# A change to a kernel

A Trainium2 kernel in raw Bass. Each change is traced through the code before it is run; then its result is given, and at the end why.

## The inputs

The reference program's inputs, by name, type and shape:

~~~text
L0_attn_inputs: float32 [32, 256, 128]
L0_attn_Wq: float32 [128, 64]
L0_attn_Wk: float32 [128, 64]
L0_attn_Wg1: float32 [128, 16]
L0_attn_Wg2: float32 [16, 64]
L0_attn_Wv: float32 [128, 128]
L0_attn_Wg: float32 [128, 128]
L0_attn_bg: float32 [128]
L0_attn_Wo: float32 [128, 128]
L0_ffn_router_w: float32 [8, 128]
L0_ffn_w1: float32 [8, 128, 256]
L0_ffn_w2: float32 [8, 256, 128]
~~~

## The kernel

This version passes the check below. Parts that the changes do not touch are left out, as marked.

~~~python
from contextlib import ExitStack
import concourse.bass as bass
from concourse import mybir
ALU = mybir.AluOpType
ACT = mybir.ActivationFunctionType
AX_X = mybir.AxisListType.X
F32 = mybir.dt.float32
F16 = mybir.dt.float16
U32 = mybir.dt.uint32
P = 128
TILES = 4
TOK = TILES * P
HEADS, DK, DV = 16, 4, 8
KW = HEADS * DK
SW = HEADS * DK * DV
EXPERTS = 8
FH = 2
GATE_NORM = 16.0
EPS = 1e-5
CQ, CK, CG, CR, CV, CO, CW = 0, 64, 128, 192, 200, 328, 456
def gla_moe_kernel(nc, x, Wq, Wk, Wg1, Wg2, Wv, Wg, bg, Wo, router_w, w1, w2, out):
    blocks = x.shape[0] * x.shape[1] // TOK
    assert blocks % 2 == 0 and blocks >= 6
    xb = x.rearrange("(n s) (c p) d -> n p (s c) d", s=2, p=P)
    ob = out.rearrange("(n s) (c p) d -> n p (s c) d", s=2, p=P)
    with ExitStack() as ctx:
        def sb(name, shape, dt=F32):
            return ctx.enter_context(nc.sbuf_tensor(name, shape, dt))
        def sem(name):
            return ctx.enter_context(nc.semaphore(name))
        def ps(name):
            return ctx.enter_context(nc.psum_tensor(name, [P, 512], F32))
        h_ps = [ps(f"h_ps{i}") for i in range(2)]
        y_ps = [ps(f"y_ps{i}") for i in range(2)]
        proj_ps = ps("proj_ps")
        state_ps = [ps(f"state_ps{i}") for i in range(2)]
        turn_ps = ps("turn_ps")
# ... lines 38 to 45 left out
        vmean = sb("vmean", [P, HEADS])
        bg_row, ones_row, bias = sb("bg_row", [1, P]), sb("ones_row", [1, P]), sb("bias", [P, P])
        ident, tri, first_half = sb("ident", [P, P]), sb("tri", [P, P]), sb("first_half", [P, P])
        second_half, last_row, decay_sum = sb("second_half", [P, P]), sb("last_row", [P, P]), sb("decay_sum", [P, P])
        expert_no = sb("expert_no", [P, TILES, EXPERTS])
        minus_half = sb("minus_half", [P, TILES * HEADS])
        x_in = [sb(f"x_in{i}", [P, TILES, P]) for i in range(2)]
        x_res = [sb(f"x_res{i}", [P, TILES, P]) for i in range(2)]
        y_out = [sb(f"y_out{i}", [P, TILES, P]) for i in range(2)]
        acc = [sb(f"acc{i}", [P, TILES, P]) for i in range(2)]
        attn = [sb(f"attn{i}", [P, TOK]) for i in range(2)]
# ... lines 57 to 65 stand in the diff
        xn = sb("xn", [P, TILES, P])
        kg_neg, kg_exp, kg_ln, log_g = (sb(n, [P, TILES, KW]) for n in ("kg_neg", "kg_exp", "kg_ln", "log_g"))
        e_pos, e_neg = sb("e_pos", [P, TILES, KW]), sb("e_neg", [P, TILES, KW])
        top, top_no = sb("top", [P, TILES, 8]), sb("top_no", [P, TILES, 8], U32)
        top_nof, gap, gap_t = sb("top_nof", [P, TILES, 8]), sb("gap", [P, TILES]), sb("gap_t", [P, TILES])
        p1, p2 = sb("p1", [P, TILES]), sb("p2", [P, TILES])
        pick1, pick2 = sb("pick1", [P, TILES, EXPERTS]), sb("pick2", [P, TILES, EXPERTS])
        kv = [sb(f"kv{i}", [P, SW]) for i in range(4)]
        carry = [sb(f"carry{i}", [P, SW]) for i in range(2)]
# ... lines 75 to 81 stand in the diff
        sil_t, fin1, fin2 = (sb(n, [P, TOK]) for n in ("sil_t", "fin1", "fin2"))
        h_act = [sb(f"h_act{i}", [P, TOK]) for i in range(2)]
        h_hi = [sb(f"h_hi{i}", [P, TOK], F16) for i in range(4)]
# ... lines 85 to 91 stand in the diff
        ln_step, rstd_done, xn_done = sem("ln_step"), sem("rstd_done"), sem("xn_done")
        xt_turned, xt_hi_done, xt_lo_done = sem("xt_turned"), sem("xt_hi_done"), sem("xt_lo_done")
        proj_done, proj_copied = sem("proj_done"), sem("proj_copied")
# ... lines 95 to 126 stand in the diff
            sp.dma_start(x_in[0][:, :, :], xb[0]).then_inc(x_loaded[0], 16)
            for dst, src in ((wall[:, CQ:CQ + KW], Wq), (wall[:, CK:CK + KW], Wk), (wall[:, CV:CV + P], Wv),
                             (wall[:, CO:CO + P], Wg), (wg1_in[:, :], Wg1), (wg2_in[:, :], Wg2),
                             (router_in[:, :], router_w), (wo[:, :], Wo),
                             (bg_row[:, :], bg.rearrange("(a n) -> a n", a=1))):
# ... lines 132 to 159 stand in the diff
            made = 0
            for m, v in ((ident, 0.0), (tri, 1.0), (first_half, 1.0), (second_half, 1.0), (last_row, 1.0),
                         (carry[0], 0.0), (carry[1], 0.0), (minus_half, -0.5)):
                pool.memset(m[:, :], v).then_inc(consts, 1)
                made += 1
            for e in range(EXPERTS):
# ... lines 166 to 168 left out
            for m, op, base, rows, cols, fill in (
                    (ident, ALU.not_equal, 0, 1, -1, 1.0),
                    (tri, ALU.is_ge, 0, -1, 1, 0.0),
                    (first_half, ALU.is_ge, P // 2 - 1, -1, 0, 0.0),
                    (second_half, ALU.is_ge, -(P // 2), 1, 0, 0.0),
# ... lines 174 to 227 stand in the diff
                for f in range(FH):
# ... lines 229 to 300 stand in the diff
            dve.tensor_reduce(vmean[:, :], wall[:, CV:CV + P].rearrange("p (h v) -> p h v", v=DV), AX_X,
                              ALU.add).then_inc(wprep, 1)
            dve.tensor_scalar(wall[:, CK:CK + KW], wall[:, CK:CK + KW], DK ** -0.5, None, ALU.mult).then_inc(wprep, 1)
            dve.wait_ge(wprep_pe, 1)
            dve.tensor_copy(wg1_t[:, :], turn_ps[0:16, 0:P]).then_inc(wprep, 1)
            dve.tensor_copy(wall[:, CR:CR + EXPERTS], turn_ps[:, P:P + EXPERTS]).then_inc(wprep, 1)
            dve.tensor_copy(bias[:, :], turn_ps[:, 2 * P:3 * P]).then_inc(wprep, 1)
            dve.wait_ge(wprep, 5)
            vv = wall[:, CV:CV + P].rearrange("p (h v) -> p h v", v=DV)
            dve.scalar_tensor_tensor(out=vv, in0=vmean[:, :].rearrange("p (h a) -> p h a", a=1).broadcast_to([P, HEADS, DV]),
                                     scalar=-1.0 / DV, in1=vv, op0=ALU.mult, op1=ALU.add).then_inc(wprep, 1)
# ... lines 312 to 327 left out
            def layer_norm(n, half, par):
                wait(dve, x_loaded[par], 16 * (half + 1))
                wait(dve, ln_step, 3 * n - 1)
                wait(dve, xn_done, n)
                wait(dve, rstd_done, n)
                for j in range(TILES):
                    i = dve.bn_stats(stats[:, j, :], x_in[par][:, j, :])
                i.then_inc(ln_step, 1)
                wait(dve, ln_step, 3 * n + 1)
                dve.sem_inc(dve_past, 1)
                for j in range(TILES):
                    i = dve.bn_aggr(moments[:, j, :], stats[:, j, :])
                i.then_inc(ln_step, 1)
                wait(dve, ln_step, 3 * n + 2)
                dve.tensor_scalar(var_eps[:, :], moments[:, :, 1], EPS, None, ALU.add).then_inc(ln_step, 1)
            def normalise(n, half, par):
                wait(dve, rstd_done, n + 1)
                wait(dve, xt_turned, n)
                for j in range(TILES):
                    i = dve.tensor_scalar(xn[:, j, :], x_in[par][:, j, :], moments[:, j, 0:1], rstd[:, j:j + 1],
                                          ALU.subtract, ALU.mult)
                i.then_inc(xn_done, 1)
            def x_low(n, par):
                wait(dve, xt_hi_done, n + 1)
                dve.tensor_tensor(xt_lo[par][:, :], turn_ps[:, :], xt_hi[par][:, :], ALU.subtract).then_inc(xt_lo_done, 1)
            def router(n, par):
# ... lines 354 to 378 left out
                for pick, pk in ((pick1, p1), (pick2, p2)):
                    i = dve.tensor_tensor(pick[:, :, :], pick[:, :, :],
                                          pk[:, :].rearrange("p (t a) -> p t a", a=1).broadcast_to([P, TILES, EXPERTS]), ALU.mult)
                i.then_inc(router_step, 1)
                wait(dve, router_step, 5 * n + 5)
                wait(dve, added, 8 * (n - 1))
                dve.tensor_tensor(mix[par][:, :, :], pick1[:, :, :], pick2[:, :, :], ALU.add).then_inc(mix_done, 1)
            def log_gate(n, par):
                wait(dve, kg_ln_done, n + 1)
                wait(dve, decay_done, n)
                dve.scalar_tensor_tensor(out=log_g[:, :, :], in0=proj[par][:, :, CG:CG + KW], scalar=0.0,
                                         in1=kg_ln[:, :, :], op0=ALU.min, op1=ALU.subtract).then_inc(log_g_done, 1)
            ORDER = (0, 2, 1, 3)
# ... lines 392 to 398 stand in the diff
            def read_state(b, bp, i):
# ... lines 400 to 406 stand in the diff
            def sum_keys(b, bp, i):
                j = ORDER[i]
                wait(dve, qs_done, 4 * b + i + 1)
                if i == 0:
                    wait(dve, o_n_done, b)
                dve.tensor_reduce(o[:, j, :].rearrange("p (h v) -> p h v", h=HEADS),
                                  qs[i % 2][:, :].rearrange("p (h k v) -> p h v k", h=HEADS, k=DK), AX_X,
# ... lines 414 to 420 stand in the diff
                dve.tensor_scalar(o_ve[:, :], o_var[:, :], 4.0 / DV, 4.0 * EPS, ALU.mult,
                                  ALU.add).then_inc(o_ve_done, 1)
            def gate_silu(b):
                wait(dve, gate_t_done, b + 1)
                wait(dve, go_done, b)
                dve.scalar_tensor_tensor(out=gate[:, :, :], in0=gate_t[:, :, :], scalar=1.0, in1=gate_in[:, :, :],
                                         op0=ALU.add, op1=ALU.mult).then_inc(gate_done, 1)
            def gated(b):
                wait(dve, o_r_done, b + 1)
                wait(dve, go_done, b)
                dve.tensor_tensor(o_n[:, :, :].rearrange("p t (h v) -> p (t h) v", v=DV),
                                  o[:, :, :].rearrange("p t (h v) -> p (t h) v", v=DV),
                                  o_r[:, :].rearrange("p (h a) -> p h a", a=1).broadcast_to([P, TILES * HEADS, DV]),
                                  ALU.mult).then_inc(o_n_done, 1)
                wait(dve, o_n_done, b + 1)
                wait(dve, gate_done, b + 1)
                wait(dve, go_turned, b)
                dve.tensor_tensor(go[:, :, :], o_n[:, :, :], gate[:, :, :], ALU.mult).then_inc(go_done, 1)
# ... lines 439 to 445 stand in the diff
            def add_expert(b, bp, e):
                wait(dve, down_done, 8 * b + e + 1)
                if e == 0:
                    wait(dve, mix_done, b + 1)
                    wait(dve, fin1_done, b - 1)
                else:
                    wait(dve, added, 8 * b + e)
# ... lines 453 to 460 left out
            def finish(b, bh, bp):
                wait(dve, attn_done, b + 1)
                wait(dve, out_done, b)
                wait(dve, added, 8 * b + 8)
                dve.tensor_tensor(fin1[:, :], acc[bp][:, :, :].rearrange("p t d -> p (t d)"), attn[bp][:, :],
                                  ALU.mult).then_inc(fin1_done, 1)
                wait(dve, fin1_done, b + 1)
                wait(dve, sil_done, b + 1)
                dve.scalar_tensor_tensor(out=fin2[:, :], in0=sil_t[:, :], scalar=1.0, in1=fin1[:, :], op0=ALU.add,
                                         op1=ALU.mult).then_inc(fin2_done, 1)
                wait(dve, fin2_done, b + 1)
                wait(dve, res_loaded[bp], 16 * (bh + 1))
                wait(dve, stored[bp], 16 * bh)
# ... lines 474 to 528 stand in the diff
            pe.wait_ge(ones_made, 1)
            pe.wait_ge(w_small, 16 * 9)
            pe.transpose(turn_ps[0:16, 0:P], wg1_in[:, :], ident[:, :])
            pe.transpose(turn_ps[:, P:P + EXPERTS], router_in[:, :], ident[0:EXPERTS, 0:EXPERTS])
            pe.matmul(turn_ps[:, 2 * P:3 * P], ones_row[:, :], bg_row[:, :], start=True, stop=True).then_inc(wprep_pe, 1)
            pe.wait_ge(wprep, 5)
            pe.matmul(proj_ps[:, 0:KW], wg1_t[:, :], wg2_in[:, :], start=True, stop=True).then_inc(wprep_pe, 1)
            pe.wait_ge(split_done, 1)
            def three(dst, a_hi, a_lo, b_hi, b_lo, start=True, stop=True):
                pe.matmul(dst, a_hi, b_hi, start=start, stop=False)
                pe.matmul(dst, a_hi, b_lo, start=False, stop=False)
                return pe.matmul(dst, a_lo, b_hi, start=False, stop=stop)
            def up(b, bp, e):
                if e == 0:
                    wait(pe, xt_lo_done, b + 1)
                    if isinstance(b, int) and b == 0:
                        pe.wait_ge(split_done, 3)
                for f in range(FH):
                    h = 2 * e + f
                    wait(pe, gelu_done, 16 * b + h - 1)
                    c = slice(f * P, (f + 1) * P)
                    three(h_ps[f][:, :], w1_hi[:, e, c], w1_lo[:, e, c], xt_hi[bp][:, :],
                          xt_lo[bp][:, :]).then_inc(up_done, 1)
            def down(b, e):
                wait(pe, lo_done, 16 * b + 2 * e + 2)
                wait(pe, added, 8 * b + e - 1)
                for j in range(TILES):
                    c = slice(j * P, (j + 1) * P)
                    for f in range(FH):
                        h = (2 * e + f) % 4
                        i = three(y_ps[e % 2][:, c], h_hi[h][:, c], h_lo[h][:, c], w2_hi[:, e, f, :],
                                  w2_lo[:, e, f, :], start=(f == 0), stop=(f == FH - 1))
                i.then_inc(down_done, 1)
# ... lines 562 to 568 stand in the diff
                three(proj_ps[:, 0:CW], xt_hi[par][:, c], xt_lo[par][:, c], wall_hi[:, :],
                      wall_lo[:, :]).then_inc(proj_done, 1)
            def states(b, i, j):
                wait(pe, kv_done, 4 * b + i + 1)
                s = j // 2
                if i < 2:
                    wait(pe, qs_done, 4 * (b - 1) + i + 3)
                    pe.matmul(state_ps[s][:, :], tri[:, :], kv[j][:, :], start=True, stop=True).then_inc(state_done, 1)
                else:
                    wait(pe, qs_done, 4 * b + i - 1)
                    wait(pe, carry_done, 2 * b + s + 1)
# ... lines 580 to 633 stand in the diff
def kernel(**inputs):
    import numpy as _np
    import concourse.bacc as _bacc
# ... lines 637 to 651 left out
~~~

## The check

Each version is built for the chip and then run in the instruction-level simulator with its race detector on. The run must end, and the outputs must be finite and agree with the reference within bounds. A version can fail by a data race, a semaphore race, a deadlock, NaN or inf, wrong values, a read of memory that it has not written, or a refusal by the build. The simulator fills memory that was never written with NaN and refuses most reads of bytes that still belong to an earlier tile.

## Change 1, to the kernel above

~~~diff
--- before.py
+++ after.py
@@ -57,9 +57,7 @@
         xt_hi = [sb(f"xt_hi{i}", [P, TOK], F16) for i in range(2)]
         xt_lo = [sb(f"xt_lo{i}", [P, TOK], F16) for i in range(2)]
         proj = [sb(f"proj{i}", [P, TILES, CW]) for i in range(2)]
-        q_dec = [sb(f"q_dec{i}", [P, TILES, KW]) for i in range(2)]
-        k_dec = [sb(f"k_dec{i}", [P, TILES, KW]) for i in range(2)]
-        carry_dec = [sb(f"carry_dec{i}", [P, 2, KW]) for i in range(2)]
+        q_dec, k_dec, carry_dec = sb("q_dec", [P, TILES, KW]), sb("k_dec", [P, TILES, KW]), sb("carry_dec", [P, 2, KW])
         mix = [sb(f"mix{i}", [P, TILES, EXPERTS]) for i in range(2)]
         stats, moments = sb("stats", [P, TILES, 6]), sb("moments", [P, TILES, 2])
         var_eps, rstd = sb("var_eps", [P, TILES]), sb("rstd", [P, TILES])
@@ -75,7 +73,7 @@
         qs = [sb(f"qs{i}", [P, SW]) for i in range(2)]
         o, o_sq = sb("o", [P, TILES, P]), sb("o_sq", [P, TILES, P])
         o_var, o_r = sb("o_var", [P, TILES * HEADS]), sb("o_r", [P, TILES * HEADS])
-        o_ve = sb("o_ve", [P, TILES * HEADS])
+        o_ve, o_ln = sb("o_ve", [P, TILES * HEADS]), sb("o_ln", [P, TILES * HEADS])
         gate_in, gate_t, gate = (sb(n, [P, TILES, P]) for n in ("gate_in", "gate_t", "gate"))
         o_n, go = sb("o_n", [P, TILES, P]), sb("go", [P, TILES, P])
         go_t = sb("go_t", [P, TOK])
@@ -85,7 +83,7 @@
         h_lo = [sb(f"h_lo{i}", [P, TOK], F16) for i in range(4)]
         w_small, w_moe, consts, ones_made = sem("w_small"), sem("w_moe"), sem("consts"), sem("ones_made")
         wprep, wprep_pe, split_done = sem("wprep"), sem("wprep_pe"), sem("split_done")
-        dve_past, pool_past = sem("dve_past"), sem("pool_past")
+        dve_past = sem("dve_past")
         x_loaded = [sem(f"x_loaded{i}") for i in range(2)]
         res_loaded = [sem(f"res_loaded{i}") for i in range(2)]
         stored = [sem(f"stored{i}") for i in range(2)]
@@ -95,32 +93,32 @@
         router_step, gap_done, gap_t_done, mix_done = sem("router_step"), sem("gap_done"), sem("gap_t_done"), sem("mix_done")
         kg_neg_done, kg_exp_done, kg_ln_done, log_g_done = (
             sem("kg_neg_done"), sem("kg_exp_done"), sem("kg_ln_done"), sem("log_g_done"))
-        decay_done, e_done, qk_done = sem("decay_done"), sem("e_done"), sem("qk_done")
+        decay_done, e_done, q_done, k_done = sem("decay_done"), sem("e_done"), sem("q_done"), sem("k_done")
         kv_done, state_done, carry_done = sem("kv_done"), sem("state_done"), sem("carry_done")
-        qs_done, o_done, o_sq_done, o_var_done, o_ve_done, o_r_done = (
-            sem("qs_done"), sem("o_done"), sem("o_sq_done"), sem("o_var_done"), sem("o_ve_done"), sem("o_r_done"))
+        qs_done, o_done, o_sq_done, o_var_done, o_ve_done, o_ln_done, o_r_done = (
+            sem("qs_done"), sem("o_done"), sem("o_sq_done"), sem("o_var_done"), sem("o_ve_done"), sem("o_ln_done"),
+            sem("o_r_done"))
         gate_in_done, gate_t_done, gate_done, o_n_done, go_done = (
             sem("gate_in_done"), sem("gate_t_done"), sem("gate_done"), sem("o_n_done"), sem("go_done"))
         go_turned, go_t_done, wo_done, attn_done = sem("go_turned"), sem("go_t_done"), sem("wo_done"), sem("attn_done")
-        up_done, gelu_done, hi_done, lo_done = sem("up_done"), sem("gelu_done"), sem("hi_done"), sem("lo_done")
+        up_done, gelu_done, lo_done = sem("up_done"), sem("gelu_done"), sem("lo_done")
         down_done, added = sem("down_done"), sem("added")
         sil_done, fin1_done, fin2_done, out_done = sem("sil_done"), sem("fin1_done"), sem("fin2_done"), sem("out_done")
         def wait(eng, s, value):
             if not isinstance(value, int) or value > 0:
                 eng.wait_ge(s, value)
-        def phases(eng, phase, tail):
+        def phases(eng, phase):
             def blk(pair, k):
                 return (2 * pair + k, pair + k // 2, k % 2)
-            phase(None, blk(0, 0), True)
-            phase(blk(0, 0), blk(0, 1), True)
-            phase(blk(0, 1), blk(1, 0), True)
-            phase(blk(1, 0), blk(1, 1), True)
+            phase(None, None, blk(0, 0))
+            phase(None, blk(0, 0), blk(0, 1))
+            phase(blk(0, 0), blk(0, 1), blk(0, 2))
+            phase(blk(0, 1), blk(0, 2), blk(0, 3))
             with eng.Fori(1, blocks // 2 - 1) as pair:
-                phase(blk(pair, 1), blk(pair, 2), True)
-                phase(blk(pair, 2), blk(pair, 3), True)
-            last = blk(0, blocks - 1)
-            phase(last, blk(0, blocks), False)
-            tail(last)
+                phase(blk(pair, 0), blk(pair, 1), blk(pair, 2))
+                phase(blk(pair, 1), blk(pair, 2), blk(pair, 3))
+            phase(blk(0, blocks - 2), blk(0, blocks - 1), None)
+            phase(blk(0, blocks - 1), None, None)
         block = ctx.enter_context(nc.Block())
         @block.sync
         def _(sp):
@@ -132,28 +130,27 @@
                 sp.dma_start(dst, src).then_inc(w_small, 16)
             sp.dma_start(w1_raw[:, :, :], w1.rearrange("e d f -> d e f")).then_inc(w_moe, 16)
             sp.dma_start(w2_raw[:, :, :, :], w2.rearrange("e (h p) d -> p e h d", p=P)).then_inc(w_moe, 16)
-            def phase(cur, nxt, more):
-                n, half, par = nxt
-                if more:
-                    if not (isinstance(n, int) and n == 0):
-                        wait(sp, xn_done, 1 * (n - 1))
-                        sp.dma_start(x_in[par][:, :, :], xb[n]).then_inc(x_loaded[par], 16)
+            def phase(prv, cur, nxt):
+                if nxt is not None and not (isinstance(nxt[0], int) and nxt[0] == 0):
+                    n, half, par = nxt
+                    wait(sp, xn_done, n - 1)
+                    sp.dma_start(x_in[par][:, :, :], xb[n]).then_inc(x_loaded[par], 16)
                 if cur is not None:
                     b, bh, bp = cur
                     wait(sp, out_done, b - 1)
                     sp.dma_start(x_res[bp][:, :, :], xb[b]).then_inc(res_loaded[bp], 16)
-                    store((n - 2, half - 1, par))
+                if prv is not None:
+                    store((prv[0] - 1, prv[1] - 1 + prv[2], 1 - prv[2]))
             def store(blk):
                 b, bh, bp = blk
                 if isinstance(b, int) and b < 0:
                     return
                 wait(sp, out_done, b + 1)
                 sp.dma_start(ob[b], y_out[bp][:, :, :]).then_inc(stored[bp], 16)
-            def tail(blk):
-                store(blk)
-                sp.wait_ge(stored[0], 16 * (blocks // 2))
-                sp.wait_ge(stored[1], 16 * (blocks // 2))
-            phases(sp, phase, tail)
+            phases(sp, phase)
+            store((blocks - 1, blocks // 2 - 1, 1))
+            sp.wait_ge(stored[0], 16 * (blocks // 2))
+            sp.wait_ge(stored[1], 16 * (blocks // 2))
         @block.gpsimd
         def _(pool):
             pool.memset(ones_row[:, :], 1.0).then_inc(ones_made, 1)
@@ -174,54 +171,38 @@
                     (last_row, ALU.is_ge, 1 - P, 1, 0, 0.0)):
                 pool.affine_select(out=m[:, :], in_=m[:, :], compare_op=op, fill=fill, base=base,
                                    pattern=[[cols, P]], channel_multiplier=rows).then_inc(consts, 1)
-            def hi(b, bp, e):
-                for f in range(FH):
-                    h = 2 * e + f
-                    wait(pool, gelu_done, 16 * b + h + 1)
-                    wait(pool, down_done, 8 * b + e - 1)
-                    pool.sem_inc(pool_past, 1)
-                    pool.tensor_copy(h_hi[h % 4][:, :], h_act[f][:, :]).then_inc(hi_done, 1)
             def outer(b, bp, j):
-                wait(pool, qk_done, 2 * b + 2)
-                wait(pool, state_done, 4 * (b - 1) + 4)
-                kk = k_dec[bp][:, j, :].rearrange("p (h k a) -> p h k a", h=HEADS, a=1).broadcast_to([P, HEADS, DK, DV])
+                if j == 0:
+                    wait(pool, k_done, b + 1)
+                    wait(pool, state_done, 4 * b)
+                kk = k_dec[:, j, :].rearrange("p (h k a) -> p h k a", h=HEADS, a=1).broadcast_to([P, HEADS, DK, DV])
                 vv = proj[bp][:, j, CV:CV + P].rearrange("p (h a v) -> p h a v", h=HEADS, a=1).broadcast_to([P, HEADS, DK, DV])
                 pool.tensor_tensor(kv[j][:, :].rearrange("p (h k v) -> p h k v", h=HEADS, k=DK), kk, vv,
                                    ALU.mult).then_inc(kv_done, 1)
-            def phase(cur, nxt, more):
-                n, half, par = nxt
-                for e in range(EXPERTS):
-                    if cur is not None:
-                        b, bh, bp = cur
-                        if e == 0:
-                            outer(b, bp, 0)
-                            outer(b, bp, 2)
-                        if e == 1:
-                            outer(b, bp, 1)
-                            outer(b, bp, 3)
-                            wait(pool, gate_done, b)
-                            pool.tensor_tensor(gate_in[:, :, :], proj[bp][:, :, CO:CO + P],
-                                               bias[:, :].rearrange("p (a n) -> p a n", a=1).broadcast_to([P, TILES, P]),
-                                               ALU.add).then_inc(gate_in_done, 1)
-                        hi(b, bp, e)
-                    if more and e == 0:
-                        wait(pool, ln_step, 3 * n + 3)
-                        wait(pool, xn_done, n)
-                        pool.tensor_tensor(rstd[:, :], var_eps[:, :], minus_half[:, 0:TILES],
-                                           ALU.pow).then_inc(rstd_done, 1)
-                    if more and e == 6:
-                        wait(pool, e_done, 3 * n + 3)
-                        wait(pool, qs_done, 4 * (n - 1))
-                        wait(pool, kv_done, 4 * (n - 1))
-                        pool.tensor_tensor(q_dec[par][:, :, :], proj[par][:, :, CQ:CQ + KW], e_pos[:, :, :],
-                                           ALU.mult).then_inc(qk_done, 1)
-                        pool.tensor_tensor(k_dec[par][:, :, :], proj[par][:, :, CK:CK + KW], e_neg[:, :, :],
-                                           ALU.mult).then_inc(qk_done, 1)
-                    if cur is not None and e == 5:
-                        wait(pool, o_ve_done, b + 1)
-                        wait(pool, o_n_done, b)
-                        pool.tensor_tensor(o_r[:, :], o_ve[:, :], minus_half[:, :], ALU.pow).then_inc(o_r_done, 1)
-            phases(pool, phase, lambda blk: None)
+            def phase(prv, cur, nxt):
+                if nxt is not None:
+                    n, half, par = nxt
+                    wait(pool, ln_step, 3 * n + 3)
+                    wait(pool, xn_done, n)
+                    pool.tensor_tensor(rstd[:, :], var_eps[:, :], minus_half[:, 0:TILES],
+                                       ALU.pow).then_inc(rstd_done, 1)
+                if cur is not None:
+                    b, bh, bp = cur
+                    wait(pool, e_done, 3 * b + 3)
+                    wait(pool, qs_done, 4 * b)
+                    pool.tensor_tensor(k_dec[:, :, :], proj[bp][:, :, CK:CK + KW], e_neg[:, :, :],
+                                       ALU.mult).then_inc(k_done, 1)
+                    outer(b, bp, 0)
+                    outer(b, bp, 2)
+                    pool.tensor_tensor(q_dec[:, :, :], proj[bp][:, :, CQ:CQ + KW], e_pos[:, :, :],
+                                       ALU.mult).then_inc(q_done, 1)
+                    outer(b, bp, 1)
+                    outer(b, bp, 3)
+                    wait(pool, gate_done, b)
+                    pool.tensor_tensor(gate_in[:, :, :], proj[bp][:, :, CO:CO + P],
+                                       bias[:, :].rearrange("p (a n) -> p a n", a=1).broadcast_to([P, TILES, P]),
+                                       ALU.add).then_inc(gate_in_done, 1)
+            phases(pool, phase)
         @block.scalar
         def _(act):
             def gelu(b, e):
@@ -229,72 +210,89 @@
                     h = 2 * e + f
                     wait(act, up_done, 16 * b + h + 1)
                     wait(act, lo_done, 16 * b + h - 1)
+                    wait(act, down_done, 8 * b + e - 1)
+                    act.activation(h_hi[h % 4][:, :], h_ps[f][:, :], ACT.Gelu)
                     act.activation(h_act[f][:, :], h_ps[f][:, :], ACT.Gelu).then_inc(gelu_done, 1)
-            def silu_tanh(b, bp):
-                wait(act, added, 8 * b + 8)
-                wait(act, fin2_done, b)
-                act.activation(sil_t[:, :], acc[bp][:, :, :].rearrange("p t d -> p (t d)"), ACT.Tanh,
-                               scale=0.5).then_inc(sil_done, 1)
-            def phase(cur, nxt, more):
-                n, half, par = nxt
+            def phase(prv, cur, nxt):
                 for e in range(EXPERTS):
                     if cur is not None:
+                        gelu(cur[0], e)
+                    if nxt is not None:
+                        n, half, par = nxt
+                        if e == 1:
+                            wait(act, xt_turned, n + 1)
+                            wait(act, up_done, 16 * (n - 1))
+                            wait(act, proj_done, 4 * (n - 1))
+                            act.activation(xt_hi[par][:, :], turn_ps[:, :], ACT.Copy).then_inc(xt_hi_done, 1)
+                        if e in (2, 3):
+                            for j in (2 * e - 4, 2 * e - 3):
+                                wait(act, proj_done, 4 * n + j + 1)
+                                if j == 0:
+                                    wait(act, gate_in_done, n - 1)
+                                    wait(act, kv_done, 4 * (n - 1))
+                                    wait(act, mix_done, n - 1)
+                                    wait(act, q_done, n - 1)
+                                    wait(act, log_g_done, n - 1)
+                                act.activation(proj[par][:, j, :], proj_ps[:, 0:CW], ACT.Copy).then_inc(proj_copied, 1)
+                        if e == 4:
+                            wait(act, gap_done, n + 1)
+                            wait(act, router_step, 5 * n - 1)
+                            act.activation(gap_t[:, :], gap[:, :], ACT.Tanh, scale=0.5).then_inc(gap_t_done, 1)
+                    if e == 4:
+                        act.preload_act_table_set("natural_log_exp_and_others")
+                    if e == 4 and cur is not None:
                         b, bh, bp = cur
-                        gelu(b, e)
-                        if e == 1 and not (isinstance(b, int) and b == 0):
-                            silu_tanh(b - 1, 1 - bp)
-                        if e == 2:
-                            wait(act, gate_in_done, b + 1)
-                            wait(act, gate_done, b)
-                            act.activation(gate_t[:, :, :], gate_in[:, :, :], ACT.Tanh, scale=0.5).then_inc(gate_t_done, 1)
-                        if e == 4:
-                            wait(act, o_done, 4 * b + 4)
-                            wait(act, o_var_done, b)
-                            act.activation(o_sq[:, :, :], o[:, :, :], ACT.Square).then_inc(o_sq_done, 1)
-                        if e == 6:
-                            wait(act, go_turned, b + 1)
-                            wait(act, wo_done, b)
-                            act.activation(go_t[:, :], turn_ps[:, :], ACT.Copy).then_inc(go_t_done, 1)
-                        if e == 7:
-                            wait(act, wo_done, b + 1)
-                            wait(act, fin1_done, b - 1)
-                            act.activation(attn[bp][:, :], turn_ps[:, :], ACT.Copy).then_inc(attn_done, 1)
-                    if more and e == 1:
-                        wait(act, xt_turned, n + 1)
-                        wait(act, up_done, 16 * (n - 1))
-                        wait(act, proj_done, 4 * (n - 1))
-                        act.activation(xt_hi[par][:, :], turn_ps[:, :], ACT.Copy).then_inc(xt_hi_done, 1)
-                    if more and e in (2, 3):
-                        for j in (2 * e - 4, 2 * e - 3):
-                            wait(act, proj_done, 4 * n + j + 1)
-                            if j == 0:
-                                wait(act, kv_done, 4 * (n - 1))
-                                wait(act, gate_in_done, n - 1)
-                                wait(act, mix_done, n - 1)
-                                wait(act, qk_done, 2 * (n - 1))
-                                wait(act, log_g_done, n - 1)
-                            act.activation(proj[par][:, j, :], proj_ps[:, 0:CW], ACT.Copy).then_inc(proj_copied, 1)
-                    if more and e == 4:
-                        wait(act, gap_done, n + 1)
-                        wait(act, router_step, 5 * n - 1)
-                        act.activation(gap_t[:, :], gap[:, :], ACT.Tanh, scale=0.5).then_inc(gap_t_done, 1)
+                        wait(act, decay_done, b + 1)
+                        wait(act, q_done, b)
+                        wait(act, carry_done, 2 * b)
+                        dec = proj_ps[:, 0:TILES * KW].rearrange("p (t k) -> p t k", t=TILES)
+                        act.activation(e_neg[:, :, :], dec, ACT.Exp, scale=-1.0 / GATE_NORM).then_inc(e_done, 1)
+                        act.activation(e_pos[:, :, :], dec, ACT.Exp, scale=1.0 / GATE_NORM).then_inc(e_done, 1)
+                        act.activation(carry_dec[:, :, :],
+                                       proj_ps[:, TILES * KW:(TILES + 2) * KW].rearrange("p (s k) -> p s k", s=2),
+                                       ACT.Exp, scale=1.0 / GATE_NORM).then_inc(e_done, 1)
+                    if e == 4 and prv is not None:
+                        m = prv[0]
+                        wait(act, o_ve_done, m + 1)
+                        wait(act, o_r_done, m)
+                        act.activation(o_ln[:, :], o_ve[:, :], ACT.Ln).then_inc(o_ln_done, 1)
+                    if e == 4 and nxt is not None:
                         wait(act, kg_neg_done, n + 1)
                         wait(act, kg_ln_done, n)
                         act.activation(kg_exp[:, :, :], kg_neg[:, :, :], ACT.Exp).then_inc(kg_exp_done, 1)
+                    if e == 4 and prv is not None:
+                        wait(act, o_ln_done, m + 1)
+                        wait(act, o_n_done, m)
+                        act.activation(o_r[:, :], o_ln[:, :], ACT.Exp, scale=-0.5).then_inc(o_r_done, 1)
+                    if e == 4 and nxt is not None:
                         wait(act, kg_exp_done, n + 1)
                         wait(act, log_g_done, n)
                         act.activation(kg_ln[:, :, :], kg_exp[:, :, :], ACT.Ln, bias=1.0).then_inc(kg_ln_done, 1)
-                    if more and e == 6:
-                        wait(act, decay_done, n + 1)
-                        wait(act, qk_done, 2 * n)
-                        wait(act, carry_done, 2 * (n - 1))
-                        dec = proj_ps[:, 0:TILES * KW].rearrange("p (t k) -> p t k", t=TILES)
-                        act.activation(e_pos[:, :, :], dec, ACT.Exp, scale=1.0 / GATE_NORM).then_inc(e_done, 1)
-                        act.activation(e_neg[:, :, :], dec, ACT.Exp, scale=-1.0 / GATE_NORM).then_inc(e_done, 1)
-                        act.activation(carry_dec[par][:, :, :],
-                                       proj_ps[:, TILES * KW:(TILES + 2) * KW].rearrange("p (s k) -> p s k", s=2),
-                                       ACT.Exp, scale=1.0 / GATE_NORM).then_inc(e_done, 1)
-            phases(act, phase, lambda blk: silu_tanh(blk[0], blk[2]))
+                    if cur is not None and e == 7:
+                        b = cur[0]
+                        wait(act, gate_in_done, b + 1)
+                        wait(act, gate_done, b)
+                        act.activation(gate_t[:, :, :], gate_in[:, :, :], ACT.Tanh, scale=0.5).then_inc(gate_t_done, 1)
+                    if prv is not None:
+                        m, mh, mp = prv
+                        if e == 1:
+                            wait(act, o_done, 4 * m + 4)
+                            wait(act, o_var_done, m)
+                            act.activation(o_sq[:, :, :], o[:, :, :], ACT.Square).then_inc(o_sq_done, 1)
+                        if e == 6:
+                            wait(act, go_turned, m + 1)
+                            wait(act, wo_done, m)
+                            act.activation(go_t[:, :], turn_ps[:, :], ACT.Copy).then_inc(go_t_done, 1)
+                        if e == 2:
+                            wait(act, added, 8 * m + 8)
+                            wait(act, fin2_done, m)
+                            act.activation(sil_t[:, :], acc[mp][:, :, :].rearrange("p t d -> p (t d)"), ACT.Tanh,
+                                           scale=0.5).then_inc(sil_done, 1)
+                        if e == 7:
+                            wait(act, wo_done, m + 1)
+                            wait(act, fin1_done, m - 1)
+                            act.activation(attn[mp][:, :], turn_ps[:, :], ACT.Copy).then_inc(attn_done, 1)
+            phases(act, phase)
         @block.vector
         def _(dve):
             dve.wait_ge(w_small, 16 * 9)
@@ -392,7 +390,7 @@
             def carry_on(b, bp, s):
                 wait(dve, state_done, 4 * b + s + 1)
                 wait(dve, state_done, 4 * (b - 1) + 4)
-                dd = carry_dec[bp][96:P, s, :].rearrange("p (h k a) -> p h k a", h=HEADS, a=1).broadcast_to([P - 96, HEADS, DK, DV])
+                dd = carry_dec[96:P, s, :].rearrange("p (h k a) -> p h k a", h=HEADS, a=1).broadcast_to([P - 96, HEADS, DK, DV])
                 dve.tensor_tensor(carry[s][96:P, :].rearrange("p (h k v) -> p h k v", h=HEADS, k=DK),
                                   state_ps[s][96:P, :].rearrange("p (h k v) -> p h k v", h=HEADS, k=DK), dd,
                                   ALU.mult).then_inc(carry_done, 1)
@@ -400,7 +398,8 @@
                 j = ORDER[i]
                 wait(dve, o_done, 4 * b + i - 1)
                 wait(dve, state_done, 4 * b + i + 1)
-                qq = q_dec[bp][:, j, :].rearrange("p (h k a) -> p h k a", h=HEADS, a=1).broadcast_to([P, HEADS, DK, DV])
+                wait(dve, q_done, b + 1)
+                qq = q_dec[:, j, :].rearrange("p (h k a) -> p h k a", h=HEADS, a=1).broadcast_to([P, HEADS, DK, DV])
                 dve.tensor_tensor(qs[i % 2][:, :].rearrange("p (h k v) -> p h k v", h=HEADS, k=DK),
                                   state_ps[j // 2][:, :].rearrange("p (h k v) -> p h k v", h=HEADS, k=DK), qq,
                                   ALU.mult).then_inc(qs_done, 1)
@@ -414,7 +413,7 @@
                                   ALU.add).then_inc(o_done, 1)
             def head_var(b):
                 wait(dve, o_sq_done, b + 1)
-                wait(dve, o_r_done, b)
+                wait(dve, o_ln_done, b)
                 dve.tensor_reduce(o_var[:, :], o_sq[:, :, :].rearrange("p t (h v) -> p (t h) v", v=DV), AX_X,
                                   ALU.add).then_inc(o_var_done, 1)
                 wait(dve, o_var_done, b + 1)
@@ -439,7 +438,7 @@
             def low(b, e):
                 for f in range(FH):
                     h = 2 * e + f
-                    wait(dve, hi_done, 16 * b + h + 1)
+                    wait(dve, gelu_done, 16 * b + h + 1)
                     wait(dve, down_done, 8 * b + e - 1)
                     dve.tensor_tensor(h_lo[h % 4][:, :], h_act[f][:, :], h_hi[h % 4][:, :],
                                       ALU.subtract).then_inc(lo_done, 1)
@@ -474,55 +473,56 @@
                 dve.scalar_tensor_tensor(out=y_out[bp][:, :, :].rearrange("p t d -> p (t d)"), in0=fin2[:, :],
                                          scalar=0.5, in1=x_res[bp][:, :, :].rearrange("p t d -> p (t d)"),
                                          op0=ALU.mult, op1=ALU.add).then_inc(out_done, 1)
-            def phase(cur, nxt, more):
-                n, half, par = nxt
+            def phase(prv, cur, nxt):
                 for e in range(EXPERTS):
-                    if more and e == 0:
-                        layer_norm(n, half, par)
+                    if nxt is not None and e == 0:
+                        layer_norm(*nxt)
+                    if prv is not None and e == 0:
+                        m, mh, mp = prv
+                        if not (isinstance(m, int) and m == 0):
+                            finish(m - 1, mh - 1 + mp, 1 - mp)
                     if cur is not None:
                         b, bh, bp = cur
-                        first = isinstance(b, int) and b == 0
                         low(b, e)
                         if e:
                             add_expert(b, bp, e - 1)
-                        elif not first:
-                            add_expert(b - 1, 1 - bp, EXPERTS - 1)
+                    if prv is not None and e == 0:
+                        add_expert(m, mp, EXPERTS - 1)
+                    if nxt is not None:
+                        n, half, par = nxt
+                        if e == 0:
+                            normalise(n, half, par)
                         if e == 1:
+                            x_low(n, par)
+                        if e == 4:
+                            router(n, par)
+                        if e == 5:
+                            log_gate(n, par)
+                    if prv is not None:
+                        if e == 0:
+                            sum_keys(m, mp, 2)
+                            sum_keys(m, mp, 3)
+                        if e == 1:
+                            gate_silu(m)
+                        if e == 2:
+                            head_var(m)
+                        if e == 5:
+                            gated(m)
+                    if cur is not None:
+                        if e == 6:
                             carry_on(b, bp, 0)
                             carry_on(b, bp, 1)
                             read_state(b, bp, 0)
                             read_state(b, bp, 1)
-                        if e == 2:
+                        if e == 7:
                             sum_keys(b, bp, 0)
                             sum_keys(b, bp, 1)
-                            if not first:
-                                finish(b - 1, bh - 1 + bp, 1 - bp)
-                        if e == 3:
                             read_state(b, bp, 2)
                             read_state(b, bp, 3)
-                            sum_keys(b, bp, 2)
-                            sum_keys(b, bp, 3)
-                        if e == 4:
-                            gate_silu(b)
-                        if e == 5:
-                            head_var(b)
-                        if e == 6:
-                            gated(b)
-                    elif e == 4:
+                    elif e == 4 and nxt is not None:
                         split_moe()
-                    if more and e == 0:
-                        normalise(n, half, par)
-                    if more and e == 1:
-                        x_low(n, par)
-                    if more and e == 4:
-                        router(n, par)
-                    if more and e == 5:
-                        log_gate(n, par)
-            def tail(blk):
-                b, bh, bp = blk
-                add_expert(b, bp, EXPERTS - 1)
-                finish(b, bh, bp)
-            phases(dve, phase, tail)
+            phases(dve, phase)
+            finish(blocks - 1, blocks // 2 - 1, 1)
         @block.tensor
         def _(pe):
             pe.wait_ge(consts, 16 + 5)
@@ -562,7 +562,7 @@
             def project(n, par, j):
                 if j == 0:
                     wait(pe, xt_lo_done, n + 1)
-                    wait(pe, e_done, 3 * n)
+                    wait(pe, e_done, 3 * (n - 1))
                 else:
                     wait(pe, proj_copied, 4 * n + j)
                 c = slice(j * P, (j + 1) * P)
@@ -580,54 +580,56 @@
                     pe.matmul(state_ps[s][:, :], tri[:, :], kv[j][:, :], start=True, stop=False)
                     pe.matmul(state_ps[s][:, :], last_row[:, :], carry[s][:, :], start=False,
                               stop=True).then_inc(state_done, 1)
-            def phase(cur, nxt, more):
-                n, half, par = nxt
+            def phase(prv, cur, nxt):
                 for e in range(EXPERTS):
                     if cur is not None:
-                        b, bh, bp = cur
-                        up(b, bp, e)
-                        if e == 1:
+                        up(cur[0], cur[2], e)
+                    if nxt is not None and e == 1:
+                        n, half, par = nxt
+                        wait(pe, xn_done, n + 1)
+                        wait(pe, attn_done, n - 2)
+                        for j in range(TILES):
+                            i = pe.transpose(turn_ps[:, j * P:(j + 1) * P], xn[:, j, :], ident[:, :])
+                        i.then_inc(xt_turned, 1)
+                    if nxt is not None and e in (2, 3):
+                        project(n, par, 2 * e - 4)
+                        project(n, par, 2 * e - 3)
+                    if cur is not None:
+                        b = cur[0]
+                        if e == 4:
+                            wait(pe, log_g_done, b + 1)
+                            wait(pe, proj_copied, 4 * b + (8 if nxt is not None else 4))
+                            pe.matmul(proj_ps[:, 0:TILES * KW], decay_sum[:, :],
+                                      log_g[:, :, :].rearrange("p t k -> p (t k)"), start=True, stop=True)
+                            dst = proj_ps[:, TILES * KW:(TILES + 2) * KW].rearrange("p (s k) -> p s k", s=2)
+                            pe.matmul(dst, second_half[:, :], log_g[:, 0:TILES:2, :], start=True, stop=False)
+                            pe.matmul(dst, first_half[:, :], log_g[:, 1:TILES:2, :], start=False,
+                                      stop=True).then_inc(decay_done, 1)
+                        if e:
+                            down(b, e - 1)
+                        if e == 6:
                             states(b, 0, 0)
                             states(b, 1, 2)
-                        if e == 2:
+                        if e == 7:
                             states(b, 2, 1)
                             states(b, 3, 3)
+                    if prv is not None:
+                        m = prv[0]
+                        if e == 0:
+                            down(m, EXPERTS - 1)
+                        if e == 6:
+                            wait(pe, go_done, m + 1)
+                            wait(pe, xt_lo_done, m + (3 if nxt is not None else 2 if cur is not None else 1))
+                            for j in range(TILES):
+                                i = pe.transpose(turn_ps[:, j * P:(j + 1) * P], go[:, j, :], ident[:, :])
+                            i.then_inc(go_turned, 1)
                         if e == 7:
-                            wait(pe, go_t_done, b + 1)
+                            wait(pe, go_t_done, m + 1)
                             for j in range(TILES):
                                 c = slice(j * P, (j + 1) * P)
                                 i = pe.matmul(turn_ps[:, c], go_t[:, c], wo[:, :], start=True, stop=True)
                             i.then_inc(wo_done, 1)
-                    if more and e == 1:
-                        wait(pe, xn_done, n + 1)
-                        wait(pe, attn_done, n - 1)
-                        for j in range(TILES):
-                            i = pe.transpose(turn_ps[:, j * P:(j + 1) * P], xn[:, j, :], ident[:, :])
-                        i.then_inc(xt_turned, 1)
-                    if more and e in (2, 3):
-                        project(n, par, 2 * e - 4)
-                        project(n, par, 2 * e - 3)
-                    if more and e == 6:
-                        wait(pe, log_g_done, n + 1)
-                        wait(pe, proj_copied, 4 * n + 4)
-                        pe.matmul(proj_ps[:, 0:TILES * KW], decay_sum[:, :],
-                                  log_g[:, :, :].rearrange("p t k -> p (t k)"), start=True, stop=True)
-                        dst = proj_ps[:, TILES * KW:(TILES + 2) * KW].rearrange("p (s k) -> p s k", s=2)
-                        pe.matmul(dst, second_half[:, :], log_g[:, 0:TILES:2, :], start=True, stop=False)
-                        pe.matmul(dst, first_half[:, :], log_g[:, 1:TILES:2, :], start=False,
-                                  stop=True).then_inc(decay_done, 1)
-                    if cur is not None:
-                        if e:
-                            down(b, e - 1)
-                        elif not (isinstance(b, int) and b == 0):
-                            down(b - 1, EXPERTS - 1)
-                        if e == 6:
-                            wait(pe, go_done, b + 1)
-                            wait(pe, xt_lo_done, b + (2 if more else 1))
-                            for j in range(TILES):
-                                i = pe.transpose(turn_ps[:, j * P:(j + 1) * P], go[:, j, :], ident[:, :])
-                            i.then_inc(go_turned, 1)
-            phases(pe, phase, lambda blk: down(blk[0], EXPERTS - 1))
+            phases(pe, phase)
 _INS = ['L0_attn_inputs', 'L0_attn_Wq', 'L0_attn_Wk', 'L0_attn_Wg1', 'L0_attn_Wg2', 'L0_attn_Wv', 'L0_attn_Wg',
         'L0_attn_bg', 'L0_attn_Wo', 'L0_ffn_router_w', 'L0_ffn_w1', 'L0_ffn_w2']
 _OUTS = [((32, 256, 128), 'float32')]
~~~

### Trace

1. Hunks in order.
   - Allocations: `q_dec`, `k_dec` and `carry_dec` become single buffers, and `o_ln` is new.
   - Semaphores: `pool_past`, `hi_done` and `qk_done` go; `q_done`, `k_done` and `o_ln_done` come.
   - `phases`: three stages `(prv, cur, nxt)`, no tail.
   - sync: load and store order.
   - Pool: the `hi` copies and the `o_r` power go; `k_dec`, `outer`, `q_dec`, `gate_in` run for `cur`.
   - ScalarE: writes `h_hi` itself, computes `o_r` by Ln and Exp, preloads a table, moves the decay exponentials to `cur`.
   - VectorE: reordered; `read_state` gains `q_done`, `head_var` waits `o_ln_done`, `low` waits `gelu_done`.
   - TensorE: decay and states move to `cur` e 4, 6, 7; output projection moves to `prv`.

2. Trips. With B blocks, phase n has nxt = n, cur = n-1, prv = n-2. The calls are (–,–,0), (–,0,1), (0,1,2), (1,2,3). Pair 1 gives (2,3,4), (3,4,5); pair B/2-2 ends at (B-3,B-2,B-1). Then come (B-2,B-1,–) and (B-1,–,–). Each block is once nxt, once cur, once prv. `blk(0, 3)` is (3, 1, 1), correct in half and parity.

3. Sync. At phase n, x_in waits `xn_done` n-1, so block n-2 in that buffer is normalised. x_res for n-1 waits `out_done` n-2, met by `finish(n-3)` at VectorE e 0 of phase n. That finish needs x_res of n-3 (sync phase n-2) and the store of n-5, also issued in phase n-2. Phase B+1 stores B-2; the trailing `store` takes B-1 after the trailing `finish`. For `(m - 1, mh - 1 + mp, 1 - mp)`, m = (4,2,0) gives (3,1,1), right.

4. Single buffers on Pool: can `k_dec` of b overwrite rows still being read? It waits `qs_done` 4b, which needs `state_done` 4b, hence `kv_done` 4b, so every outer of b-1 has ended. The same wait covers `q_dec`, read only by `read_state`. New readers have `k_done` b+1 in `outer` and `q_done` b+1 in `read_state`. `kv[j]` is guarded by `state_done` 4b at j == 0. Outer 2, 1 and 3 follow that wait in program order.

5. `e_pos`, `e_neg`, `carry_dec` rewrites wait `q_done` b and `carry_done` 2b. `q_dec` is issued after `outer(b, bp, 0)` waited `k_done`, so `q_done` also proves the `e_neg` read ended. `carry_on` has no wait on `e_done`: is `carry_dec` ready? Its `state_done` 4b+s+1 follows `kv_done`, `k_done`, and Pool's `e_done` 3b+3, the count reached only with the third Exp. Ordered.

6. `proj[par]` at phase n still holds n-2. The copy at j 0 waits `gate_in_done` n-1, `kv_done` 4(n-1), `mix_done`, `q_done` and `log_g_done` n-1, covering all printed readers.

7. Bank `proj_ps`. Phase 3: `project(3, 1, 0)` waits `e_done` 6, the exponentials of blocks 0 and 1; block 2's decay comes only at e 4 of this phase. That decay waits `proj_copied` 4·2+8 = 16, all four copies of block 3. In phase B there is no nxt, and 4b+4 = 4B is reached. `log_gate(n)` waits `decay_done` n before overwriting `log_g`.

8. Bank `turn_ps`. xt of n waits `attn_done` n-2. The go transposes of m = n-2 wait `xt_lo_done` n+1. In phase B no xt transpose carries the `attn_done` wait, so could go of B-2 overwrite the bank before attn of B-3 is copied? `go_done` B-1 comes from `gated(B-2)` at e 5, and at e 0 VectorE ran `finish(B-3)`, which waits `attn_done` B-2. The chain holds, and again in phase B+1 through `finish(B-2)`.

9. `h_hi`. The first Gelu carries no increment; `low` waits on the second's `gelu_done`. The Trainium skill's PSUM page calls the ScalarE queue strict FIFO, and the two write different buffers, so the later increment covers the earlier write. Reuse: h and h-4 share a slot, and `down_done` 8b+e-1 proves expert e-2's down ended, which itself followed its `lo_done`. `h_act[f]` has `lo_done` 16b+h-1. At e 0 of a block the wait is 8b-1, expert 6 of b-1; at e 1 it is 8b, expert 7, issued on TensorE at e 0 after `up(cur, 0)`. The rounded Gelu and its residual keep the old split.

10. Does TensorE lock with ScalarE at e 2 and 3? Project 1 waits for copy 0, behind `gelu(b, 2)`. That needs up 2 (already issued), `low(b, 1)`, and `down_done` 8b+1, issued at e 1. Project 3 needs copy 2 behind `gelu(b, 3)`, needing `low(b, 2)` and down 1, issued at the end of TensorE's e 2. Both are upstream.

11. e 4 on ScalarE: gelu 4, gap_t, exponentials, Ln. `gap_done` needs router after `add_expert(b, bp, 3)`; its down follows the decay matmuls, whose waits are old. `o_ve_done` comes from `head_var` at e 2. Lines in `router` are left out, so the placing of the `kg_neg` write is not judged. No printed wait closes a cycle.

12. `o_r`: Ln then Exp with scale -0.5 equals power -0.5, and `o_ve` includes 4·EPS, so it is positive. `o_ln` is rewritten after `o_r_done` m, `o_r` after `o_n_done` m. `o_ve` is rewritten after `o_ln_done` b. The preloaded set name holds both exp and ln in the Trainium skill's ScalarE page; the preload method's builder behaviour is not printed.

13. States and o. i = 2 waits `qs_done` 4b+1 and `carry_done` 2b+1, so bank 0 is read out. `qs` slot reuse waits `o_done` 4b+i-1; `sum_keys(m, mp, 2)` and 3 run at e 0 of the next phase, before the next `read_state`. `o` is rewritten only after `o_n_done` b, set by `gated(b-1)` at e 5, before e 7.

14. `acc[bp]`: `add_expert(b, bp, 0)` rewrites block b-2's sums, also read by ScalarE's sil. `finish(b-2)` at e 0 of that phase waited `sil_done` b-1. `attn` waits `fin1_done` m-1. `mix` waits `added` 8(n-1), met at e 0. Gate: gate_t of b at e 7 waits `gate_done` b, and `gate_silu(b)` runs in the next phase at e 1.

15. Startup. `split_moe` runs in phase 0 at e 4 after the router; `up(0, 0, 0)` is in phase 1 and waits `split_done` 3. The last phase skips it by `nxt is not None`.

16. Weighing: no printed access is left unordered and no wait lacks its increment. The riskiest new access is the go transpose in phase B over `turn_ps`, closed by `wait(dve, attn_done, b + 1)` in `finish`. Next is the unsignalled `h_hi` Gelu. Remaining doubt is the preload call and left-out lines. The forecast is a pass.

Verdict before the run: it passes the check (chance of passing: 86 in 100).

### Result

The version passed the check.

## Why change 1 passed

A near version deadlocked:

~~~text
DeadlockException: Deadlock detected!
simulate(): machine quiescent with 49 timeline(s) still parked — deadlock:
  core 0 I-1339: parked on SemWait { wait: SyncWait { sync_type: semaphore, id: 156, ant_name: Some("down_done"), wait_mode: sem_ge_imm, wait_value: Some(2), wait_reg: None }, receive_overhead_ns: 11 }
  core 0 I-167: parked on SemWait { wait: SyncWait { sync_type: semaphore, id: 131, ant_name: Some("e_done"), wait_mode: sem_ge_imm, wait_value: Some(3), wait_reg: None }, receive_overhead_ns: 35 }
[cut]
~~~

From that version to this one:

~~~diff
--- before.py
+++ after.py
@@ -563,5 +563,5 @@
                 if j == 0:
                     wait(pe, xt_lo_done, n + 1)
-                    wait(pe, e_done, 3 * n)
+                    wait(pe, e_done, 3 * (n - 1))
                 else:
                     wait(pe, proj_copied, 4 * n + j)
~~~

The place most easily broken is the reuse of `proj_ps` by `project`. The change moves the decay matmuls and exponentials of block b from the `nxt` stage to the `cur` stage. In phase n, TensorE runs `project(n, par, 0)` at e 2, while block n-1's decay comes at e 4. The last exponentials that can be finished are therefore those of block n-2, and `wait(pe, e_done, 3 * (n - 1))` asks for exactly that. It still keeps the bank from being overwritten before they are read. Block n-1's decay then waits `proj_copied` 4b+8, all four copies of block n.

The near version kept `3 * n`. At n = 1 that is `e_done` 3, the exponentials of block 0. These need decay matmuls that stand later on the parked TensorE queue, so the wait can never be met. The message shows a wait for `e_done` 3: likely this one, or Pool's `3 * b + 3`, also 3 at block 0. The wait for `down_done` 2 is likely `add_expert(b, bp, 1)` on VectorE, since `down(b, 1)` comes after `project` at e 2. The rule, that an in-order queue cannot wait for its own later work, follows from the code; the message agrees.

On a chip. No chip run of this version is shown, and a pass in the simulator leaves that open.

The trace in hindsight. Step 7 decided it: `project(3, 1, 0)` waits `e_done` 6, and block 2's decay comes only at e 4, so the bank is free and the wait can be met. It did not spell out that a count of 9 there would hang. Step 10 tested projects 1 and 3 for a lock, leaving project 0 to step 7.

Step 11 is false in "whose waits are old": the decay's `proj_copied` wait is 4b+8, which asks for the four copies made at e 2 and 3 of the same phase. They precede e 4 on ScalarE, so no cycle follows.

Step 9 drew completion order from a strict FIFO queue, an inference the checker accepted. The pass settles, for the checker, the preload call and the parts of `router` left out.

To carry over. When a pipeline change moves a producer to a later stage, recount every wait on its semaphore that guards buffer reuse, and check that the count can be reached by work ahead of the waiter on its own in-order queue.
